# A change to a kernel

A Trainium2 kernel in raw Bass. Each change is traced through the code before it is run; then its result is given, and at the end why.

## The inputs

The reference program's inputs, by name, type and shape:

~~~text
L0_attn_X: float32 [2, 1024, 128]
L0_attn_Wq: float32 [16, 128, 128]
L0_attn_bq: float32 [16, 128]
L0_attn_Wk: float32 [16, 128, 128]
L0_attn_bk: float32 [16, 128]
L0_attn_Wv: float32 [16, 128, 64]
L0_attn_bv: float32 [16, 64]
L0_attn_Wo: float32 [1024, 128]
L0_attn_bo: float32 [128]
L0_attn_gamma: float32 [128]
L0_attn_beta: float32 [128]
L0_attn_lam: float32 []
L0_ffn_index_b: int32 [256]
L0_ffn_index_t: int32 [256]
L0_ffn_sw1: float32 [64, 128]
L0_ffn_sb1: float32 [64]
L0_ffn_sw2: float32 [64, 128]
L0_ffn_sb2: float32 [64]
L0_ffn_sw3: float32 [128, 64]
L0_ffn_sb3: float32 [128]
L0_ffn_s_ln_g: float32 [64]
L0_ffn_s_ln_b: float32 [64]
L0_ffn_sg_w: float32 [1, 128]
L0_ffn_sg_b: float32 [1]
L0_ffn_eg_w: float32 [8, 128]
L0_ffn_eg_b: float32 [8]
L0_ffn_exp_bias: float32 [8]
L0_ffn_ew1: float32 [8, 64, 128]
L0_ffn_eb1: float32 [8, 64]
L0_ffn_ew2: float32 [8, 64, 128]
L0_ffn_eb2: float32 [8, 64]
L0_ffn_ew3: float32 [8, 128, 64]
L0_ffn_eb3: float32 [8, 128]
L0_ffn_sel_ln_g: float32 [64]
L0_ffn_sel_ln_b: float32 [64]
L1_attn_wq_w: float32 [128, 128]
L1_attn_wq_b: float32 [128]
L1_attn_wk_w: float32 [128, 128]
L1_attn_wk_b: float32 [128]
L1_attn_wv_w: float32 [128, 128]
L1_attn_wv_b: float32 [128]
L1_attn_wo_w: float32 [128, 128]
L1_attn_wo_b: float32 [128]
L1_ffn_W_r: float32 [128, 128]
L1_ffn_W_k: float32 [128, 128]
L1_ffn_W_v: float32 [128, 128]
L1_ffn_mu_r: float32 [128]
L1_ffn_mu_k: float32 [128]
~~~

## The kernel

This version passes the check below. Parts that the changes do not touch are left out, as marked.

~~~python
import concourse.bass as bass
from concourse import mybir
from contextlib import ExitStack
F32 = mybir.dt.float32
F16 = mybir.dt.float16
I32 = mybir.dt.int32
ALU = mybir.AluOpType
ACT = mybir.ActivationFunctionType
AX = mybir.AxisListType
B, T, E = 2, 1024, 128
NT = T // 128
TT = B * NT
N = B * T
HF = 512
H0, D0 = 16, 64
H1, D1 = 16, 8
G1 = 4
NX, HE = 8, 64
M = 256
EPS = 1e-5
# ... lines 21 to 24 left out
def two_layers(nc, a, out):
    ctx = ExitStack()
    with ctx:
        def sb(name, shape, dt=F32):
            return ctx.enter_context(nc.sbuf_tensor(name, shape, dt))
        def sem(name):
            return ctx.enter_context(nc.semaphore(name))
        PS = ctx.enter_context(nc.psum_tensor("PS", [128, 8, 512], F32))
        OT, MISC = PS[:, 6, :], PS[:, 7, :]
        TRB = PS[:, 6, :]
        x = sb("x", [128, TT, E])
        xT = sb("xT", [128, N])
        t1 = sb("t1", [128, TT, E])
        t2 = sb("t2", [128, TT, E])
        t3 = sb("t3", [128, TT, E])
        yT = sb("yT", [128, N])
        ering = sb("ering", [128, 8, 2, HF])
        eflat = ering[:, :, :, :].rearrange("p a b c -> p (a b c)")
# ... lines 43 to 49 left out
        wk_s = sb("wk_s", [128, 128])
        wv_s = sb("wv_s", [128, 2, D0])
        wq_raw = sb("wq_raw", [128, 128])
        wo_s = sb("wo_s", [128, E])
        ident = sb("ident", [128, 128])
        ident16 = sb("ident16", [128, 128], F16)
        ones = sb("ones", [128, 64])
        wt = sb("wt", [128, 8, 128])
        SW12T, WQT, WKT, WVT, WOT, WRT, WCT, WVV = range(8)
        ew1T = sb("ew1T", [128, NX * HE])
        ew2T = sb("ew2T", [128, NX * HE])
        ew3T = sb("ew3T", [HE, NX, E])
        small = sb("small", [128, 320])
        sw3T, gwT = small[0:HE, 0:128], small[:, 128:137]
        bqk = small[:, 256:304].rearrange("p (h i) -> p h i", i=3)
        bv_b = sb("bv_b", [128, H0 * D0])
        gam_b = sb("gam_b", [128, E])
        bet_b = sb("bet_b", [128, E])
        sb12_b = sb("sb12_b", [128, 2 * HE])
        sb3_b = sb("sb3_b", [128, E])
        eb1_b = sb("eb1_b", [128, NX * HE])
        eb2_b = sb("eb2_b", [128, NX * HE])
        selg_b = sb("selg_b", [128, HE])
        selb_b = sb("selb_b", [128, HE])
        xb_b = sb("xb_b", [128, NX])
        gb_b = sb("gb_b", [128, 1 + NX])
        wvb_b = sb("wvb_b", [128, E])
        eb3 = sb("eb3", [NX, E])
        cols = sb("cols", [128, 16])
        BO, WOB, MUR, MUK, SLG, SLB, LAM, ZERO, PIDX, OMR, OMK = range(11)
        ib_b = sb("ib_b", [128, 2, M], I32)
        icol = sb("icol", [128, 2, 2], I32)
# ... lines 82 to 88 left out
        mv = sb("mv", [128, TT, 2])
# ... lines 90 to 93 left out
        rstd = sb("rstd", [128, TT])
        var = sb("var", [128, 2, TT])
        row = sb("row", [1, 10, 128])
        pcol = sb("pcol", [128, 18])
        bias1 = sb("bias1", [1, 2, 128])
# ... lines 99 to 105 left out
        gt = sb("gt", [128, 2, 48])
        def flat(t):
            return t[:, :, :].rearrange("p a b -> p (a b)")
        def r16(lo, n):
            return region[:, lo:lo + n]
        QT = [r16(b * 2048, 2048).rearrange("p (s t) -> p s t", s=2) for b in range(2)]
        QX = [r16(4096 + b * 2048, 2048).rearrange("p (s t) -> p s t", s=2) for b in range(2)]
        KT = [r16(8192 + b * 2048, 2048).rearrange("p (g s t) -> p g s t", g=2, s=2) for b in range(2)]
        E1 = [eflat[:, i * T:i * T + T] for i in range(4)]
        E2 = [eflat[:, (4 + i) * T:(4 + i) * T + T] for i in range(4)]
        PT = [[v.rearrange("p (k q) -> p k q", k=4) for v in pair] for pair in (
            (flat(t2), flat(t3)), (flat(va), acc[:, :, :, :].rearrange("p b s t -> p (b s t)")),
            (r16(16384, 4096).bitcast(F32), r16(20480, 4096).bitcast(F32)))]
# ... lines 119 to 124 stand in the diff
        QN = r16(0, 8192).rearrange("p (g t) -> p g t", g=G1)
        KN = r16(8192, 8192).rearrange("p (g t) -> p g t", g=G1)
        QZ = [[t[:, :].bitcast(F16).rearrange("p (g t) -> p g t", g=2) for t in (flat(t1), flat(t2))],
              [r16(16384 + i * 4096, 4096).rearrange("p (g t) -> p g t", g=2) for i in range(2)]]
# ... lines 129 to 135 stand in the diff
        s_ld_wk = sem("s_ld_wk")
        s_ld_wv = sem("s_ld_wv")
        s_ld_wo = sem("s_ld_wo")
        s_ident_ok = sem("s_ident_ok")
# ... lines 140 to 145 stand in the diff
        s_xt_mm = sem("s_xt_mm")
        s_xt_ev = sem("s_xt_ev")
        s_yinit = sem("s_yinit")
# ... lines 149 to 159 left out
        s_on_ok = sem("s_on_ok")
        s_y_mm = sem("s_y_mm")
        s_y_ok = sem("s_y_ok")
        s_khi_ok = sem("s_khi_ok")
        s_klo_ok = sem("s_klo_ok")
# ... lines 165 to 170 left out
        s_v_ev = sem("s_v_ev")
# ... lines 172 to 215 left out
        s_exps1 = sem("s_exps1")
        s_pv1 = sem("s_pv1")
# ... lines 218 to 228 left out
        s_stv_ok = sem("s_stv_ok")
        s_os1_ok = sem("s_os1_ok")
# ... lines 231 to 235 left out
        s_var_ok = sem("s_var_ok")
        s_root_ok = sem("s_root_ok")
# ... lines 238 to 257 left out
            def link(ins):
                count[0] += 1
                ins.then_inc(done, 1)
                eng.wait_ge(done, count[0])
            return link
        block = ctx.enter_context(nc.Block())
        last0 = 2 * H0
# ... lines 265 to 269 left out
        Y_PAIR, Q_PAIR = 2, 0
        def at_least(eng, done, count):
            if not isinstance(count, int) or count > 0:
                eng.wait_ge(done, count)
        last1 = 2 * G1
        def turns1(u):
            return 2 * (u % 3)
        def bc(name, n):
            return a[name].rearrange("(o n) -> o n", o=1).to_broadcast([128, n])
        def glu(t):
            return t[:, :, 0:HE], t[:, :, HE:2 * HE]
# ... lines 281 to 341 stand in the diff
                    sp.wait_ge(s_rb_dma[(n - 1) % 2][half], 16 * ((n - 1) // 2 + 1))
                sp.dma_start(scr[half].rearrange("(p t) -> p t", t=4), rr[:, n % 2, 0, 4 * half:4 * half + 4]).then_inc(s_row_dma, 16)
                sp.wait_ge(s_row_dma, 16 * (2 * n + half + 1))
# ... lines 345 to 353 left out
            for n in range(-1, last0 + 1):
# ... lines 355 to 365 left out
                if own and b == 0 and h + 1 < H0:
                    sp.wait_ge(s_k0_mm, 2 * (n + 2))
                    sp.dma_start(wk_s[:, :], a["L0_attn_Wk"][h + 1]).then_inc(s_ld_wk, 16)
                if own and n % 4 == 2 and n + 2 < last0:
# ... lines 370 to 377 stand in the diff
            sp.wait_ge(s_b1_ok, 2)
# ... lines 379 to 430 left out
        def _(pool):
            P = nc.gpsimd
            link = chained(pool, s_pool_chain)
            for idt in (ident, ident16):
                link(P.memset(idt[:, :], 0.0))
# ... lines 436 to 445 stand in the diff
                    pool.wait_ge(s_q_mm, 2 * h)
                P.tensor_scalar(wq_s[:, :], wq_raw[:, :], SCALE0, 1.0, ALU.mult, ALU.mult).then_inc(s_wqs_ok, 1)
            def subtract(n, s):
# ... lines 449 to 455 left out
            for n in range(last0):
                h, b = divmod(n, 2)
                for s in range(8):
# ... lines 459 to 464 stand in the diff
            link(P.tensor_copy(fi, ib_b[:, :, :]))
# ... lines 466 to 489 left out
            P.memset(cols[:, ZERO:ZERO + 1], 0.0).then_inc(s_b1_ok, 1)
# ... lines 491 to 497 stand in the diff
            def weigh1(hf):
# ... lines 499 to 511 left out
            def add_out1(hf):
                n, qh = divmod(hf, 2)
                at = slice(n % 2 * T + qh * HF, n % 2 * T + qh * HF + HF)
# ... lines 515 to 518 left out
            P.memset(region[:, 16384:24576], 0.0).then_inc(s_zero_ok, 1)
            pool.wait_ge(s_x3_ok, TT)
            P.memset(flat(t2), 0.0).then_inc(s_zero_ok, 1)
# ... lines 522 to 528 stand in the diff
                if n + 1 < last1:
# ... lines 530 to 538 left out
        @block.scalar
# ... lines 540 to 562 stand in the diff
                act.wait_ge(s_max, u + 1)
# ... lines 564 to 568 left out
            def keep_t(n, s, i):
                half = s // 4
# ... lines 571 to 574 left out
                A.activation(PT[(2 * n + half) % 3][i][:, :, (s % 4) * 128:(s % 4) * 128 + 128],
                             TRB.rearrange("p (k q) -> p k q", k=4), ACT.Copy).then_inc(s_tr_ev, 1)
            def high_k(m, part):
# ... lines 578 to 584 stand in the diff
                at_least(act, s_fill, 16 * (m - 1))
                A.activation(QT[m % 2][:, 0, :], PS[:, Q_PAIR:Q_PAIR + 2, :].rearrange("p a b -> p (a b)"),
                             ACT.Identity, bias=bqk[:, m // 2, 0:1]).then_inc(s_qhi_ok, 1)
            for n in range(-1, last0 + 1):
                prv, own, nxt = n >= 1, 0 <= n < last0, n + 1 < last0
# ... lines 590 to 602 stand in the diff
                    if own:
# ... lines 604 to 630 left out
            for i in range(32):
# ... lines 632 to 636 left out
                    act.wait_ge(s_pcol_ok, 1)
# ... lines 638 to 644 stand in the diff
            def ct_copy1(i):
# ... lines 646 to 654 left out
            for n in range(-1, last1 + 1):
                for t in range(32):
                    if 0 <= n < last1:
# ... lines 658 to 672 stand in the diff
                    if t == 15 and n >= 1:
# ... lines 674 to 688 left out
        def _(dve):
            V = nc.vector
# ... lines 691 to 718 stand in the diff
                dve.wait_ge(s_fill, u + 1)
                V.tensor_reduce(nmx[:, 2 * s + p:2 * s + p + 1], PS[:, bank:bank + 2, :].rearrange("p a b -> p (a b)"),
                                AX.X, ALU.max, negate=True).then_inc(s_max, 1)
            def weigh(n, b, s):
                q = 8 * n + s
                dve.wait_ge(s_exp, 2 * q + 2)
                V.reciprocal(rr[:, b, :, s], sums[:, s, :]).then_inc(s_rr_ok, 1)
                dve.wait_ge(s_rr_ok, q + 1)
                V.tensor_scalar(rho[:, s:s + 1], sums[:, s, 0:1], rr[:, b, 1, s:s + 1], cols[:, LAM:LAM + 1], ALU.mult,
# ... lines 728 to 734 stand in the diff
                V.scalar_tensor_tensor(out=QT[m % 2][:, 1, :], in0=PS[:, Q_PAIR:Q_PAIR + 2, :].rearrange("p a b -> p (a b)"),
                                       scalar=bqk[:, m // 2, 0:1], in1=QT[m % 2][:, 0, :], op0=ALU.add,
                                       op1=ALU.subtract).then_inc(s_qlo_ok, 1)
            def normalise(n):
# ... lines 739 to 742 left out
                V.tensor_tensor(on[:, :].rearrange("p (t q) -> p t q", t=4), MISC.rearrange("p (t q) -> p t q", t=4),
                                RB[n % 2][:, :].rearrange("p (q t) -> p t q", t=4), ALU.mult).then_inc(s_on_ok, 1)
# ... lines 745 to 754 stand in the diff
                p, b, i = v // 4, v // 2 % 2, v % 2
# ... lines 756 to 761 stand in the diff
            for n in range(-1, last0 + 1):
                prv, own, nxt = n >= 1, 0 <= n < last0, n + 1 < last0
                for s in range(8):
                    if s == 7 and prv:
                        normalise(n - 1)
                    if s == 0 and 1 <= n <= last0 - 2:
# ... lines 768 to 787 stand in the diff
# ... lines 788 to 1005 left out
            for i in range(4):
# ... lines 1007 to 1012 left out
                V.tensor_tensor(t3f[:, 512 * i:512 * i + 512], t2f[:, 512 * i:512 * i + 512],
                                x[:, 4 * i:4 * i + 4, :].rearrange("p a b -> p (a b)"),
                                ALU.add).then_inc(s_o_ok, 1)
        @block.tensor
        def _(pe):
# ... lines 1018 to 1051 stand in the diff
                u = 16 * n + v
                bank = ring(v)
                if v == 0:
# ... lines 1055 to 1060 stand in the diff
                    pe.wait_ge(s_qlo_ok, n + 2)
# ... lines 1062 to 1102 left out
            def project_q(m):
                pe.wait_ge(s_wqs_ok, m // 2 + 1)
                if m >= 1:
                    pe.wait_ge(s_exp, 16 * (m - 1) + 3)
                for i in range(2):
                    at = m % 2 * T + i * HF
                    mm = MM(PS[:, Q_PAIR + i, :], wq_s[:, :], xT[:, at:at + HF], start=True, stop=True)
# ... lines 1110 to 1135 stand in the diff
                            start=True, stop=True)
                mm.then_inc(s_v_mm, 1)
            for n in range(-1, last0 + 1):
                prv, own, nxt = n >= 1, 0 <= n < last0, n + 1 < last0
                for s in range(8):
                    later = own if s >= 3 else prv
                    m = n if s >= 3 else n - 1
                    if own:
# ... lines 1144 to 1151 stand in the diff
                            if nxt:
                                pe.wait_ge(s_klo_ok, 2 * (n + 2))
# ... lines 1154 to 1156 left out
                    if own:
# ... lines 1158 to 1172 stand in the diff
            def tiles(done, op):
# ... lines 1174 to 1277 left out
            def maxima1(m, t):
# ... lines 1279 to 1285 left out
                at = turns1(2 * c)
                k0 = b * T + kh * HF
                for i in range(2):
                    r = slice(64 * i, 64 * i + 64)
# ... lines 1290 to 1307 stand in the diff
                for q in range(4):
# ... lines 1309 to 1313 left out
            for n in range(-1, last1 + 1):
                own, nxt = 0 <= n < last1, n + 1 < last1
# ... lines 1316 to 1326 stand in the diff
                    if t == 14 and n >= 1:
# ... lines 1328 to 1356 left out
            def o_tile(i):
# ... lines 1358 to 1370 stand in the diff
    import concourse.bacc as _bacc
# ... lines 1372 to 1383 left out
~~~

## The check

Each version is built for the chip and then run in the instruction-level simulator with its race detector on. The run must end, and the outputs must be finite and agree with the reference within bounds. A version can fail by a data race, a semaphore race, a deadlock, NaN or inf, wrong values, a read of memory that it has not written, or a refusal by the build. The simulator fills memory that was never written with NaN and refuses most reads of bytes that still belong to an earlier tile.

## Change 1, to the kernel above

~~~diff
--- before.py
+++ after.py
@@ -119,6 +119,7 @@
         VS = [v.rearrange("p (k c) -> p k c", k=4) for v in (
             vslot[:, 0:4, :].rearrange("p k c -> p (k c)"), vslot[:, 4:8, :].rearrange("p k c -> p (k c)"),
             r16(12288, 1024).bitcast(F32), r16(13312, 1024).bitcast(F32), r16(14336, 1024).bitcast(F32))]
+        rawf = r16(16384, 8192).bitcast(F32)
         RB = (osb, rcp)
         scr = nc.dram_tensor("scr", [2, HF], F32, kind="Internal").ap()
         scr1 = nc.dram_tensor("scr1", [4 * HF], F32, kind="Internal").ap()
@@ -129,7 +130,9 @@
         hs1 = eflat[:, 2 * HF:3 * HF].bitcast(F16).rearrange("p (i c) -> p i c", i=2)
         vst = acc[:, :, :, :].rearrange("p b s t -> p b (s t)").rearrange(
             "p b (k j c) -> p b k j c", k=NT, j=G1)
-        s_ld_x = sem("s_ld_x")
+        s_ld_x = [sem(f"s_ld_x{i}") for i in range(2)]
+        s_ld_b = sem("s_ld_b")
+        s_ld_l0 = sem("s_ld_l0")
         s_ld_w = sem("s_ld_w")
         s_ld_c = sem("s_ld_c")
         s_ld_wq = sem("s_ld_wq")
@@ -140,6 +143,8 @@
         s_ones_ok = sem("s_ones_ok")
         s_dve_chain = sem("s_dve_chain")
         s_pool_chain = sem("s_pool_chain")
+        s_bias_mm = sem("s_bias_mm")
+        s_bias_ev = sem("s_bias_ev")
         s_wprep_mm = sem("s_wprep_mm")
         s_wprep_ev = sem("s_wprep_ev")
         s_xn_ok = sem("s_xn_ok")
@@ -281,61 +286,66 @@
         @block.sync
         def _(sp):
             xv = a["L0_attn_X"].rearrange("b (k p) e -> p (b k) e", p=128)
-            for i in range(4):
-                sp.dma_start(x[:, 4 * i:4 * i + 4, :], xv[:, 4 * i:4 * i + 4, :]).then_inc(s_ld_x, 16)
-            sp.dma_start(eflat[0:16, 2900:3028], a["L0_attn_bq"]).then_inc(s_ld_w, 16)
-            for k in range(4):
-                sp.dma_start(eflat[0:16, 3028 + 64 * k:3092 + 64 * k],
-                             a["L0_attn_bk"][:, 64 * (k // 2):64 * (k // 2) + 64]).then_inc(s_ld_w, 16)
+            def load_x(i):
+                sp.dma_start(x[:, 4 * i:4 * i + 4, :], xv[:, 4 * i:4 * i + 4, :]).then_inc(s_ld_x[i // 2], 16)
+            def col(i, nme, done, n=128, lo=0):
+                sp.dma_start(cols[lo:lo + n, i:i + 1], a[nme].rearrange("(p o) -> p o", o=1)).then_inc(done, 16)
+            def raw(i):
+                return rawf[:, 128 * i:128 * i + 128]
+            load_x(0)
+            load_x(1)
             sp.dma_start(wq_raw[:, :], a["L0_attn_Wq"][0]).then_inc(s_ld_wq, 16)
+            sp.dma_start(rawf[0:16, 2900:3028], a["L0_attn_bq"]).then_inc(s_ld_b, 16)
+            for k in range(2):
+                sp.dma_start(rawf[0:16, 3028 + 128 * k:3156 + 128 * k].rearrange("h (c d) -> h c d", c=2),
+                             a["L0_attn_bk"][:, 64 * k:64 * k + 64].unsqueeze(1).to_broadcast([16, 2, 64])).then_inc(s_ld_b, 16)
             sp.dma_start(wk_s[:, :], a["L0_attn_Wk"][0]).then_inc(s_ld_wk, 16)
+            load_x(2)
+            load_x(3)
+            sp.dma_start(cols[:, LAM:LAM + 1], a["L0_attn_lam"].rearrange("(o n) -> o n", o=1).to_broadcast([128, 1])).then_inc(s_ld_l0, 16)
             sp.dma_start(wv_s[:, :, :], a["L0_attn_Wv"][0:2].rearrange("h e d -> e h d")).then_inc(s_ld_wv, 16)
-            for k in range(2):
-                sp.dma_start(wo_s[64 * k:64 * k + 64, :], a["L0_attn_Wo"][0:D0, :]).then_inc(s_ld_wo, 16)
-            def raw(i):
-                return eflat[:, 128 * i:128 * i + 128]
-            sp.dma_start(raw(0)[0:64, :], a["L0_ffn_sw1"]).then_inc(s_ld_w, 16)
-            sp.dma_start(raw(0)[64:128, :], a["L0_ffn_sw2"]).then_inc(s_ld_w, 16)
-            for i, nme in enumerate(("L1_attn_wq_w", "L1_attn_wk_w", "L1_attn_wv_w", "L1_attn_wo_w",
-                                     "L1_ffn_W_r", "L1_ffn_W_k", "L1_ffn_W_v")):
-                sp.dma_start(raw(1 + i), a[nme]).then_inc(s_ld_w, 16)
-            sp.dma_start(raw(8)[0:1, :], a["L0_ffn_sg_w"]).then_inc(s_ld_w, 16)
-            sp.dma_start(raw(8)[1:9, :], a["L0_ffn_eg_w"]).then_inc(s_ld_w, 16)
-            for i, nme in ((9, "L0_ffn_ew1"), (13, "L0_ffn_ew2")):
-                sp.dma_start(eflat[:, 128 * i:128 * i + 512].rearrange("p (k d) -> p k d", k=4), a[nme].rearrange("(k e) h d -> (e h) k d", k=4)).then_inc(s_ld_w, 16)
-            sp.dma_start(eflat[:, 2304:2816].rearrange("p (e h) -> p e h", e=NX), a["L0_ffn_ew3"].rearrange("e d h -> d e h")).then_inc(s_ld_w, 16)
-            sp.dma_start(eflat[:, 2816:2880], a["L0_ffn_sw3"]).then_inc(s_ld_w, 16)
-            def col(i, nme, n=128, lo=0):
-                sp.dma_start(cols[lo:lo + n, i:i + 1], a[nme].rearrange("(p o) -> p o", o=1)).then_inc(s_ld_c, 16)
-            col(BO, "L0_attn_bo")
-            col(WOB, "L1_attn_wo_b")
-            col(MUR, "L1_ffn_mu_r")
-            col(MUK, "L1_ffn_mu_k")
-            col(SLG, "L0_ffn_s_ln_g", HE)
-            col(SLB, "L0_ffn_s_ln_b", HE)
-            sp.dma_start(cols[:, LAM:LAM + 1], a["L0_attn_lam"].rearrange("(o n) -> o n", o=1).to_broadcast([128, 1])).then_inc(s_ld_c, 16)
-            sp.dma_start(bv_b[:, :], a["L0_attn_bv"].rearrange("h (o d) -> o (h d)", o=1).to_broadcast([128, H0 * D0])).then_inc(s_ld_c, 16)
-            sp.dma_start(gam_b[:, :], bc("L0_attn_gamma", E)).then_inc(s_ld_c, 16)
-            sp.dma_start(bet_b[:, :], bc("L0_attn_beta", E)).then_inc(s_ld_c, 16)
-            sp.dma_start(sb12_b[:, 0:HE], bc("L0_ffn_sb1", HE)).then_inc(s_ld_c, 16)
-            sp.dma_start(sb12_b[:, HE:2 * HE], bc("L0_ffn_sb2", HE)).then_inc(s_ld_c, 16)
-            sp.dma_start(sb3_b[:, :], bc("L0_ffn_sb3", E)).then_inc(s_ld_c, 16)
-            sp.dma_start(eb1_b[:, :], a["L0_ffn_eb1"].rearrange("e (o h) -> o (e h)", o=1).to_broadcast([128, NX * HE])).then_inc(s_ld_c, 16)
-            sp.dma_start(eb2_b[:, :], a["L0_ffn_eb2"].rearrange("e (o h) -> o (e h)", o=1).to_broadcast([128, NX * HE])).then_inc(s_ld_c, 16)
-            sp.dma_start(selg_b[:, :], bc("L0_ffn_sel_ln_g", HE)).then_inc(s_ld_c, 16)
-            sp.dma_start(selb_b[:, :], bc("L0_ffn_sel_ln_b", HE)).then_inc(s_ld_c, 16)
-            sp.dma_start(xb_b[:, :], bc("L0_ffn_exp_bias", NX)).then_inc(s_ld_c, 16)
-            sp.dma_start(gb_b[:, 0:1], bc("L0_ffn_sg_b", 1)).then_inc(s_ld_c, 16)
-            sp.dma_start(gb_b[:, 1:9], bc("L0_ffn_eg_b", NX)).then_inc(s_ld_c, 16)
-            sp.dma_start(wvb_b[:, :], bc("L1_attn_wv_b", E)).then_inc(s_ld_c, 16)
-            sp.dma_start(eb3[:, :], a["L0_ffn_eb3"]).then_inc(s_ld_c, 16)
-            sp.dma_start(ib_b[:, 0, :], bc("L0_ffn_index_b", M)).then_inc(s_ld_c, 16)
-            sp.dma_start(ib_b[:, 1, :], bc("L0_ffn_index_t", M)).then_inc(s_ld_c, 16)
-            for i, nme in enumerate(("L0_ffn_index_b", "L0_ffn_index_t")):
+            def load_weights():
+                sp.dma_start(raw(0)[0:64, :], a["L0_ffn_sw1"]).then_inc(s_ld_w, 16)
+                sp.dma_start(raw(0)[64:128, :], a["L0_ffn_sw2"]).then_inc(s_ld_w, 16)
+                for i, nme in enumerate(("L1_attn_wq_w", "L1_attn_wk_w", "L1_attn_wv_w", "L1_attn_wo_w",
+                                         "L1_ffn_W_r", "L1_ffn_W_k", "L1_ffn_W_v")):
+                    sp.dma_start(raw(1 + i), a[nme]).then_inc(s_ld_w, 16)
+                sp.dma_start(raw(8)[0:1, :], a["L0_ffn_sg_w"]).then_inc(s_ld_w, 16)
+                sp.dma_start(raw(8)[1:9, :], a["L0_ffn_eg_w"]).then_inc(s_ld_w, 16)
+                for i, nme in ((9, "L0_ffn_ew1"), (13, "L0_ffn_ew2")):
+                    sp.dma_start(rawf[:, 128 * i:128 * i + 512].rearrange("p (k d) -> p k d", k=4), a[nme].rearrange("(k e) h d -> (e h) k d", k=4)).then_inc(s_ld_w, 16)
+                sp.dma_start(rawf[:, 2304:2816].rearrange("p (e h) -> p e h", e=NX), a["L0_ffn_ew3"].rearrange("e d h -> d e h")).then_inc(s_ld_w, 16)
+                sp.dma_start(rawf[:, 2816:2880], a["L0_ffn_sw3"]).then_inc(s_ld_w, 16)
+            def load_rest():
                 for k in range(2):
-                    sp.dma_start(icol[:, i, k:k + 1], a[nme][k * 128:k * 128 + 128].rearrange("(p o) -> p o", o=1)).then_inc(s_ld_c, 16)
-            sp.dma_start(bias1[0:1, 0, :], a["L1_attn_wq_b"].rearrange("(o n) -> o n", o=1)).then_inc(s_ld_c, 16)
-            sp.dma_start(bias1[0:1, 1, :], a["L1_attn_wk_b"].rearrange("(o n) -> o n", o=1)).then_inc(s_ld_c, 16)
+                    sp.dma_start(wo_s[64 * k:64 * k + 64, :], a["L0_attn_Wo"][0:D0, :]).then_inc(s_ld_wo, 16)
+                col(BO, "L0_attn_bo", s_ld_l0)
+                col(WOB, "L1_attn_wo_b", s_ld_c)
+                col(MUR, "L1_ffn_mu_r", s_ld_c)
+                col(MUK, "L1_ffn_mu_k", s_ld_c)
+                col(SLG, "L0_ffn_s_ln_g", s_ld_c, HE)
+                col(SLB, "L0_ffn_s_ln_b", s_ld_c, HE)
+                sp.dma_start(gam_b[:, :], bc("L0_attn_gamma", E)).then_inc(s_ld_c, 16)
+                sp.dma_start(bet_b[:, :], bc("L0_attn_beta", E)).then_inc(s_ld_c, 16)
+                sp.dma_start(sb12_b[:, 0:HE], bc("L0_ffn_sb1", HE)).then_inc(s_ld_c, 16)
+                sp.dma_start(sb12_b[:, HE:2 * HE], bc("L0_ffn_sb2", HE)).then_inc(s_ld_c, 16)
+                sp.dma_start(sb3_b[:, :], bc("L0_ffn_sb3", E)).then_inc(s_ld_c, 16)
+                sp.dma_start(eb1_b[:, :], a["L0_ffn_eb1"].rearrange("e (o h) -> o (e h)", o=1).to_broadcast([128, NX * HE])).then_inc(s_ld_c, 16)
+                sp.dma_start(eb2_b[:, :], a["L0_ffn_eb2"].rearrange("e (o h) -> o (e h)", o=1).to_broadcast([128, NX * HE])).then_inc(s_ld_c, 16)
+                sp.dma_start(selg_b[:, :], bc("L0_ffn_sel_ln_g", HE)).then_inc(s_ld_c, 16)
+                sp.dma_start(selb_b[:, :], bc("L0_ffn_sel_ln_b", HE)).then_inc(s_ld_c, 16)
+                sp.dma_start(xb_b[:, :], bc("L0_ffn_exp_bias", NX)).then_inc(s_ld_c, 16)
+                sp.dma_start(gb_b[:, 0:1], bc("L0_ffn_sg_b", 1)).then_inc(s_ld_c, 16)
+                sp.dma_start(gb_b[:, 1:9], bc("L0_ffn_eg_b", NX)).then_inc(s_ld_c, 16)
+                sp.dma_start(wvb_b[:, :], bc("L1_attn_wv_b", E)).then_inc(s_ld_c, 16)
+                sp.dma_start(eb3[:, :], a["L0_ffn_eb3"]).then_inc(s_ld_c, 16)
+                sp.dma_start(ib_b[:, 0, :], bc("L0_ffn_index_b", M)).then_inc(s_ld_c, 16)
+                sp.dma_start(ib_b[:, 1, :], bc("L0_ffn_index_t", M)).then_inc(s_ld_c, 16)
+                for i, nme in enumerate(("L0_ffn_index_b", "L0_ffn_index_t")):
+                    for k in range(2):
+                        sp.dma_start(icol[:, i, k:k + 1], a[nme][k * 128:k * 128 + 128].rearrange("(p o) -> p o", o=1)).then_inc(s_ld_c, 16)
+                sp.dma_start(bias1[0:1, 0, :], a["L1_attn_wq_b"].rearrange("(o n) -> o n", o=1)).then_inc(s_ld_c, 16)
+                sp.dma_start(bias1[0:1, 1, :], a["L1_attn_wk_b"].rearrange("(o n) -> o n", o=1)).then_inc(s_ld_c, 16)
             def spread_r(n, half):
                 sp.wait_ge(s_rr_ok, 8 * n + 4 * half + 4)
                 if n >= 1:
@@ -370,8 +380,13 @@
                     sp.wait_ge(s_v_mm, n + 2)
                     sp.dma_start(wv_s[:, :, :], a["L0_attn_Wv"][(n + 2) // 2:(n + 2) // 2 + 2].rearrange(
                         "h e d -> e h d")).then_inc(s_ld_wv, 16)
+                if n == -1:
+                    load_weights()
                 if n + 1 < last0:
                     swap_q(n + 1)
+                if n == -1:
+                    sp.dma_start(bv_b[:, :], a["L0_attn_bv"].rearrange("h (o d) -> o (h d)", o=1).to_broadcast([128, H0 * D0])).then_inc(s_ld_l0, 16)
+                    load_rest()
                 if own:
                     spread_r(n, 0)
             sp.wait_ge(s_wprep_ev, 3)
@@ -436,10 +451,6 @@
                 P.affine_select(out=idt[:, :], in_=idt[:, :], compare_op=ALU.not_equal, fill=1.0, base=0,
                                 pattern=[[-1, 128]], channel_multiplier=1).then_inc(s_ident_ok, 1)
             P.memset(ones[:, :], 1.0).then_inc(s_ones_ok, 1)
-            pool.wait_ge(s_ones_ok, 1)
-            link(P.memset(yT[:, :], 0.0))
-            pool.wait_ge(s_ld_c, 16 * N_CONST)
-            P.tensor_scalar(yT[:, :], yT[:, :], cols[:, BO:BO + 1], None, ALU.add).then_inc(s_yinit, 1)
             def scale_q(h):
                 pool.wait_ge(s_ld_wq, 16 * (h + 1))
                 if h > 0:
@@ -459,6 +470,7 @@
                     subtract(n, s)
                     if s == 6 and b == 0 and h + 1 < H0:
                         scale_q(h + 1)
+            pool.wait_ge(s_ld_c, 16 * N_CONST)
             pool.wait_ge(s_pv_mm, last0)
             fi = t3[:, 0:4, :].rearrange("p a c -> p (a c)").rearrange("p (k m) -> p k m", k=2)
             fc = t3[:, 4, 0:4].rearrange("p (k m) -> p k m", k=2)
@@ -491,7 +503,7 @@
             def keep_v1(n):
                 g, b = divmod(n, 2)
                 if n >= 2:
-                    pool.wait_ge(s_pv1, 8 * (n - 1))
+                    pool.wait_ge(s_pv1, 30 * (n - 1))
                 pool.wait_ge(s_v1_ev, 1)
                 P.tensor_copy(vst[:, b, :, :, 0:8], va[:, b * NT:b * NT + NT, 32 * g:32 * g + 32].rearrange(
                     "p k (j d) -> p k j d", j=4)).then_inc(s_stv_ok, 1)
@@ -522,7 +534,7 @@
             pool.wait_ge(s_x3t_mm, 4)
             pool.wait_ge(s_msk_ok, 2)
             P.memset(flat(t1), 0.0).then_inc(s_zero_ok, 1)
-            pool.wait_ge(s_yinit, 2)
+            pool.wait_ge(s_yinit, 1)
             for n in range(-1, last1 + 1):
                 if 0 <= n < last1:
                     parts1(2 * n + 1)
@@ -540,23 +552,29 @@
         def _(act):
             A = nc.scalar
             roots = [0]
-            def root():
+            def root(lo=0, hi=TT):
                 roots[0] += 1
                 act.wait_ge(s_var_ok, roots[0])
-                A.activation(var[:, 1, :], var[:, 0, :], ACT.Sqrt).then_inc(s_root_ok, 1)
-            root()
-            act.wait_ge(s_wprep_mm, 1)
+                A.activation(var[:, 1, lo:hi], var[:, 0, lo:hi], ACT.Sqrt).then_inc(s_root_ok, 1)
+            def keep_x(i, bank):
+                act.wait_ge(s_xt_mm, i + 1)
+                A.activation(xT[:, 512 * i:512 * i + 512], PS[:, bank, :], ACT.Copy).then_inc(s_xt_ev, 1)
+            def keep_w(i):
+                act.wait_ge(s_wprep_mm, i + 1)
+                if i == 0:
+                    A.activation(sw3T, MISC[0:64, 0:128], ACT.Copy)
+                    A.activation(gwT, MISC[:, 128:137], ACT.Copy).then_inc(s_wprep_ev, 1)
+                    return
+                dst, np = WPREP(wt, ew1T, ew2T, ew3T)[i - 1]
+                A.activation(dst, MISC[0:np, :], ACT.Copy).then_inc(s_wprep_ev, 1)
+            act.wait_ge(s_bias_mm, 1)
             A.activation(bqk[:, :, 0], PS[:, 4, 256:272], ACT.Copy, scale=SCALE0)
             A.activation(bqk[:, :, 1], PS[:, 4, 288:304], ACT.Copy)
-            A.activation(bqk[:, :, 2], PS[:, 4, 320:336], ACT.Copy)
-            A.activation(sw3T, PS[0:64, 4, 0:128], ACT.Copy)
-            A.activation(gwT, PS[:, 4, 128:137], ACT.Copy).then_inc(s_wprep_ev, 1)
-            for i in range(4):
-                act.wait_ge(s_xt_mm, i + 1)
-                A.activation(xT[:, 512 * i:512 * i + 512], PS[:, i, :], ACT.Copy).then_inc(s_xt_ev, 1)
-            for i, (bank, dst, np) in enumerate(WPREP(wt, ew1T, ew2T, ew3T)):
-                act.wait_ge(s_wprep_mm, i + 2)
-                A.activation(dst, PS[0:np, bank, :], ACT.Copy).then_inc(s_wprep_ev, 1)
+            A.activation(bqk[:, :, 2], PS[:, 4, 320:336], ACT.Copy).then_inc(s_bias_ev, 1)
+            root(0, NT)
+            keep_x(0, 0)
+            keep_x(1, 1)
+            root(NT, TT)
             def exponent(n, s, p):
                 u = 16 * n + 2 * s + p
                 bank = ring(2 * s + p)
@@ -578,7 +596,7 @@
                 act.wait_ge(s_k0_mm, 2 * m + part + 1)
                 if part == 0:
                     at_least(act, s_fill, 16 * (m - 1))
-                A.activation(KT[m % 2][:, part, 0, :], MISC, ACT.Identity,
+                A.activation(KT[m % 2][:, part, 0, :], PS[:, 2, :] if (m, part) == (0, 1) else MISC, ACT.Identity,
                              bias=bqk[:, m // 2, 1 + part:2 + part]).then_inc(s_khi_ok, 1)
             def high_q(m):
                 act.wait_ge(s_q_mm, m + 1)
@@ -590,13 +608,26 @@
                 for s in range(8):
                     later = own if s >= 3 else prv
                     m = n if s >= 3 else n - 1
-                    if s in (1, 2) and nxt:
+                    if s in (1, 2) and nxt and own:
                         high_k(n + 1, s - 1)
+                    if s == 2 and n == -1:
+                        act.wait_ge(s_bias_ev, 1)
+                        high_q(0)
+                        high_k(0, 0)
+                        high_k(0, 1)
+                        A.activation(gt[:, 0, 0:1], bqk[:, 0, 0:1], ACT.Exp)
+                    if s == 0 and n == 0:
+                        keep_x(2, 6)
+                        keep_x(3, 3)
+                    if 3 <= s < 7 and n == 0:
+                        keep_w(2 * s - 6)
                     if later:
                         keep_t(m, (s + 5) % 8, 0)
                     if own:
                         exponent(n, s, 0)
-                    if s == 2 and nxt:
+                    if 3 <= s < 6 and n == 0:
+                        keep_w(2 * s - 5)
+                    if s == 2 and nxt and own:
                         high_q(n + 1)
                     if later:
                         keep_t(m, (s + 5) % 8, 1)
@@ -638,7 +669,7 @@
                 A.activation(hs1[:, i % 2, :], PS[:, 4 + i % 4, :], ACT.Identity, scale=pcol[:, 8 + qk:9 + qk],
                              bias=pcol[:, 10 + 4 * qk + g:11 + 4 * qk + g]).then_inc(s_p1_x, 1)
             def copy_out1(hf):
-                act.wait_ge(s_pv1, 4 * (hf + 1))
+                act.wait_ge(s_pv1, 15 * (hf + 1))
                 if hf > 0:
                     act.wait_ge(s_on1_ok, hf)
                 A.activation(osb[:, :], OT, ACT.Copy).then_inc(s_os1_ok, 1)
@@ -658,15 +689,15 @@
                         c = 32 * n + t
                         act.wait_ge(s_scores1, c + 1)
                         if c >= 8:
-                            act.wait_ge(s_pv1, (c - 8) // 4 + 1)
+                            act.wait_ge(s_pv1, 15 * ((c - 8) // 16) + 2 * ((c - 8) % 16 // 2) + 1)
                         at = turns1(64 * (n + 1) + 2 * t + 1)
                         A.activation(ering[:, c % 8, :, :], PS[:, at:at + 2, :], ACT.Exp,
                                      scale=SCALE1).then_inc(s_exps1, 1)
-                    if t == 2 and n >= 1:
+                    if t == 3 and n >= 1:
                         copy_out1(2 * n - 1)
-                    if t == 3 and 0 <= n < last1:
+                    if t == 4 and 0 <= n < last1:
                         ct_copy1(2 * n + 1)
-                    if t == 18 and 0 <= n < last1:
+                    if t == 19 and 0 <= n < last1:
                         copy_out1(2 * n)
                     if t == 19 and n + 1 < last1:
                         ct_copy1(2 * (n + 1))
@@ -691,28 +722,32 @@
             link = chained(dve, s_dve_chain)
             A3 = lambda ap, n: ap.unsqueeze(1).to_broadcast([128, n, ap.shape[1]])
             B3 = lambda ap, w: ap.unsqueeze(2).to_broadcast([128, ap.shape[1], w])
-            def stats(tile):
-                for i in range(TT):
+            def stats(tile, lo=0, hi=TT):
+                for i in range(lo, hi):
                     ins = V.bn_stats(st6[:, i, :], tile(i))
                 link(ins)
-                for i in range(TT):
+                for i in range(lo, hi):
                     ins = V.bn_aggr(mv[:, i, :], st6[:, i, :])
                 link(ins)
-                V.tensor_scalar(var[:, 0, :], mv[:, :, 1], EPS, None, ALU.add).then_inc(s_var_ok, 1)
+                V.tensor_scalar(var[:, 0, lo:hi], mv[:, lo:hi, 1], EPS, None, ALU.add).then_inc(s_var_ok, 1)
                 norms[0] += 1
                 dve.wait_ge(s_root_ok, norms[0])
-                link(V.reciprocal(rstd[:, :], var[:, 1, :]))
-                link(V.tensor_tensor(var[:, 1, :], rstd[:, :], rstd[:, :], ALU.mult))
-                link(V.tensor_tensor(var[:, 1, :], var[:, 1, :], var[:, 0, :], ALU.mult))
-                link(V.tensor_scalar(var[:, 1, :], var[:, 1, :], -0.5, 1.5, ALU.mult, ALU.add))
-                link(V.tensor_tensor(rstd[:, :], rstd[:, :], var[:, 1, :], ALU.mult))
+                r, v0, v1 = rstd[:, lo:hi], var[:, 0, lo:hi], var[:, 1, lo:hi]
+                link(V.reciprocal(r, v1))
+                link(V.tensor_tensor(v1, r, r, ALU.mult))
+                link(V.tensor_tensor(v1, v1, v0, ALU.mult))
+                link(V.tensor_scalar(v1, v1, -0.5, 1.5, ALU.mult, ALU.add))
+                link(V.tensor_tensor(r, r, v1, ALU.mult))
+            def norm_x(lo):
+                for i in range(lo, lo + NT):
+                    V.tensor_scalar(t1[:, i, :], x[:, i, :], mv[:, i, 0:1], rstd[:, i:i + 1], ALU.subtract,
+                                    ALU.mult).then_inc(s_xn_ok, 1)
             norms = [0]
-            dve.wait_ge(s_ld_x, 64)
-            stats(lambda i: x[:, i, :])
-            for i in range(TT):
-                V.tensor_scalar(t1[:, i, :], x[:, i, :], mv[:, i, 0:1], rstd[:, i:i + 1], ALU.subtract,
-                                ALU.mult).then_inc(s_xn_ok, 1)
-            dve.wait_ge(s_ld_c, 16 * N_CONST)
+            dve.wait_ge(s_ld_x[0], 32)
+            stats(lambda i: x[:, i, :], 0, NT)
+            norm_x(0)
+            dve.wait_ge(s_ld_x[1], 32)
+            stats(lambda i: x[:, i, :], NT, TT)
             def maximum(n, s, p):
                 u = 16 * n + 2 * s + p
                 bank = ring(2 * s + p)
@@ -728,7 +763,8 @@
                                 ALU.mult).then_inc(s_rho_ok, 1)
             def low_k(m, part):
                 dve.wait_ge(s_khi_ok, 2 * m + part + 1)
-                V.scalar_tensor_tensor(out=KT[m % 2][:, part, 1, :], in0=MISC, scalar=bqk[:, m // 2, 1 + part:2 + part],
+                V.scalar_tensor_tensor(out=KT[m % 2][:, part, 1, :],
+                                       in0=PS[:, 2, :] if (m, part) == (0, 1) else MISC, scalar=bqk[:, m // 2, 1 + part:2 + part],
                                        in1=KT[m % 2][:, part, 0, :], op0=ALU.add, op1=ALU.subtract).then_inc(s_klo_ok, 1)
             def low_q(m):
                 dve.wait_ge(s_qhi_ok, m + 1)
@@ -745,10 +781,12 @@
             def add_out(n):
                 at = slice(n % 2 * T, n % 2 * T + T)
                 dve.wait_ge(s_y_mm, n + 1)
-                if n == 0:
-                    dve.wait_ge(s_yinit, 1)
-                if n >= 2:
-                    dve.wait_ge(s_y_ok, n - 1)
+                if n < 2:
+                    dve.wait_ge(s_ld_l0, 48)
+                    V.tensor_scalar(yT[:, at], PS[:, Y_PAIR:Y_PAIR + 2, :].rearrange("p a b -> p (a b)"),
+                                    cols[:, BO:BO + 1], None, ALU.add).then_inc(s_y_ok, 1)
+                    return
+                dve.wait_ge(s_y_ok, n - 1)
                 V.tensor_tensor(yT[:, at], yT[:, at], PS[:, Y_PAIR:Y_PAIR + 2, :].rearrange("p a b -> p (a b)"),
                                 ALU.add).then_inc(s_y_ok, 1)
             def keep_v(v):
@@ -756,6 +794,8 @@
                 dve.wait_ge(s_v_mm, v + 1)
                 if v >= 4:
                     at_least(dve, s_pv_mm, v - 2)
+                elif v == 0:
+                    dve.wait_ge(s_ld_l0, 48)
                 V.tensor_tensor(v_slot(p, b, i), MISC.rearrange("p (k d) -> p k d", k=4),
                                 bv_b[:, 128 * p:128 * p + 128].unsqueeze(1).to_broadcast([128, 4, 128]),
                                 ALU.add).then_inc(s_v_ev, 1)
@@ -768,20 +808,30 @@
                         keep_v(n + 1)
                     if own:
                         maximum(n, s, 0)
+                    if n == 0 and s == 1:
+                        dve.wait_ge(s_ld_l0, 48)
+                    if n == 0 and s == 7:
+                        keep_v(0)
                     if own if s else prv:
                         weigh(n if s else n - 1, (n if s else n - 1) % 2, (s + 7) % 8)
                     if s == 0 and n >= 2:
                         add_out(n - 2)
-                    if s in (1, 2) and nxt:
+                    if s in (1, 2) and nxt and own:
                         low_k(n + 1, s - 1)
+                    if s == 2 and n == -1:
+                        dve.wait_ge(s_bias_ev, 1)
+                        low_q(0)
+                        low_k(0, 0)
+                        low_k(0, 1)
+                        norm_x(NT)
                     if own:
                         maximum(n, s, 1)
-                    if s == 2 and nxt:
+                    if s == 2 and nxt and own:
                         low_q(n + 1)
-                    if s == 7 and n == -1:
-                        keep_v(0)
+                    if s == 7 and n == 0:
                         keep_v(1)
             add_out(last0 - 1)
+            dve.wait_ge(s_ld_c, 16 * N_CONST)
             link(V.tensor_scalar(gam_b[:, :], gam_b[:, :], OUT_SCALE, None, ALU.mult))
             link(V.tensor_scalar(bet_b[:, :], bet_b[:, :], OUT_SCALE, None, ALU.mult))
             link(V.tensor_tensor(x[:, :, :], x[:, :, :], A3(bet_b[:, :], TT), ALU.add))
@@ -1018,34 +1068,34 @@
             MM = nc.tensor.matmul
             TR = nc.tensor.transpose
             pe.wait_ge(s_ident_ok, 2)
-            pe.wait_ge(s_ld_w, 16 * N_W)
-            TR(PS[:, 4, 256:272], eflat[0:16, 2900:3028], ident[0:16, 0:16])
-            TR(PS[:, 4, 288:304], eflat[0:16, 3028:3156], ident[0:16, 0:16])
-            TR(PS[:, 4, 320:336], eflat[0:16, 3156:3284], ident[0:16, 0:16])
-            TR(PS[0:64, 4, 0:128], eflat[:, 2816:2880], ident[:, :])
-            TR(PS[:, 4, 128:137], eflat[0:9, 1024:1152], ident[0:9, 0:9]).then_inc(s_wprep_mm, 1)
-            for i in range(TT):
-                pe.wait_ge(s_xn_ok, i + 1)
-                mm = TR(PS[:, i // 4, (i % 4) * 128:(i % 4) * 128 + 128], t1[:, i, :], ident[:, :])
-                if i % 4 == 3:
-                    mm.then_inc(s_xt_mm, 1)
-            raw = [[0, 1, 2, 3], [4, 5, 6, 7], [9, 10, 11, 12], [13, 14, 15, 16]]
-            for i in range(6):
-                bank = (5, 6, 7, 0, 1, 2)[i]
-                if bank < 3:
-                    pe.wait_ge(s_xt_ev, bank + 1)
+            pe.wait_ge(s_ld_b, 48)
+            TR(PS[:, 4, 256:272], rawf[0:16, 2900:3028], ident[0:16, 0:16])
+            TR(PS[:, 4, 288:304], rawf[0:16, 3028:3156], ident[0:16, 0:16])
+            TR(PS[:, 4, 320:336], rawf[0:16, 3156:3284], ident[0:16, 0:16]).then_inc(s_bias_mm, 1)
+            def turn_x(i, bank):
+                for k in range(4):
+                    pe.wait_ge(s_xn_ok, 4 * i + k + 1)
+                    mm = TR(PS[:, bank, k * 128:k * 128 + 128], t1[:, 4 * i + k, :], ident[:, :])
+                mm.then_inc(s_xt_mm, 1)
+            def turn_w(i):
+                if i == 0:
+                    pe.wait_ge(s_ld_w, 16 * N_W)
+                    pe.wait_ge(s_klo_ok, 4)
+                    TR(MISC[0:64, 0:128], rawf[:, 2816:2880], ident[:, :])
+                    TR(MISC[:, 128:137], rawf[0:9, 1024:1152], ident[0:9, 0:9]).then_inc(s_wprep_mm, 1)
+                    return
+                pe.wait_ge(s_wprep_ev, i)
                 for j in range(4):
-                    if i < 4:
-                        src = eflat[:, 128 * raw[i][j]:128 * raw[i][j] + 128]
-                        mm = TR(PS[:, bank, 128 * j:128 * j + 128], src, ident[:, :])
+                    if i <= 4:
+                        at = 128 * ([0, 1, 2, 3], [4, 5, 6, 7], [9, 10, 11, 12], [13, 14, 15, 16])[i - 1][j]
+                        mm = TR(MISC[:, 128 * j:128 * j + 128], rawf[:, at:at + 128], ident[:, :])
                     else:
-                        e = (i - 4) * 4 + j
-                        mm = TR(PS[0:64, bank, 128 * j:128 * j + 128], eflat[:, 2304 + 64 * e:2304 + 64 * e + 64],
-                                ident[:, :])
+                        e = (i - 5) * 4 + j
+                        mm = TR(MISC[0:64, 128 * j:128 * j + 128], rawf[:, 2304 + 64 * e:2304 + 64 * e + 64], ident[:, :])
                 mm.then_inc(s_wprep_mm, 1)
-            pe.wait_ge(s_wprep_ev, 7)
-            pe.wait_ge(s_xt_ev, 4)
-            pe.wait_ge(s_ones_ok, 1)
+            turn_x(0, 0)
+            turn_x(1, 1)
+            pe.wait_ge(s_xt_ev, 2)
             def scores(n, s, p):
                 b = n % 2
                 v = 2 * s + p
@@ -1055,6 +1105,10 @@
                     pe.wait_ge(s_klo_ok, 2 * (n + 1))
                     pe.wait_ge(s_qlo_ok, n + 1)
                     pe.wait_ge(s_qx_dma, 32 * (n + 1))
+                if n == 0 and v == 1:
+                    pe.wait_ge(s_bias_ev, 1)
+                if n == 0 and v == 3:
+                    pe.wait_ge(s_xt_ev, 4)
                 if v == 3 and n >= 2:
                     pe.wait_ge(s_y_ok, n - 1)
                 elif v == 7 and n + 1 < last0:
@@ -1110,26 +1164,32 @@
                 mm.then_inc(s_q_mm, 1)
             def project_k(m, part):
                 pe.wait_ge(s_ld_wk, 16 * (m // 2 + 1))
-                if part == 1:
+                dst = MISC
+                if (m, part) == (0, 1):
+                    dst = PS[:, 2, :]
+                elif part == 1:
                     pe.wait_ge(s_klo_ok, 2 * m + 1)
-                elif m >= 1:
-                    pe.wait_ge(s_v_ev, min(m + 1, last0))
+                elif m == 1:
+                    pe.wait_ge(s_klo_ok, 2)
+                    pe.wait_ge(s_xt_ev, 4)
+                elif m >= 2:
+                    pe.wait_ge(s_v_ev, m + 1)
                     at_least(pe, s_on_ok, m - 2)
                 for c in range(2):
                     at = m % 2 * T + c * HF
-                    mm = MM(MISC[64 * c:64 * c + 64, :], wk_s[:, 64 * part:64 * part + 64], xT[:, at:at + HF],
+                    mm = MM(dst[64 * c:64 * c + 64, :], wk_s[:, 64 * part:64 * part + 64], xT[:, at:at + HF],
                             start=True, stop=True)
                 mm.then_inc(s_k0_mm, 1)
             def project_v(v):
                 p, b, i = v // 4, v // 2 % 2, v % 2
                 pe.wait_ge(s_ld_wv, 16 * (p + 1))
                 if v == 0:
-                    pe.wait_ge(s_klo_ok, 2)
-                elif v == 1:
-                    pe.wait_ge(s_v_ev, 1)
+                    pe.wait_ge(s_wprep_ev, 7)
+                elif v <= 2:
+                    pe.wait_ge(s_v_ev, v)
                 else:
-                    at_least(pe, s_on_ok, v - 2)
-                    pe.wait_ge(s_klo_ok, 2 * min(v, last0))
+                    pe.wait_ge(s_on_ok, v - 2)
+                    pe.wait_ge(s_klo_ok, 2 * v)
                 for j in range(4):
                     at = b * T + (4 * i + j) * 128
                     mm = MM(MISC[:, j * 128:j * 128 + 128], xT[:, at:at + 128], wv_s[:, :, :].rearrange("p h d -> p (h d)"),
@@ -1144,8 +1204,19 @@
                         scores(n, s, 0)
                     if s == 0 and n >= 2:
                         to_out(n - 2)
-                    if s == 2 and nxt:
+                    if s == 0 and n == -1:
+                        project_q(0)
+                        project_k(0, 0)
+                        project_k(0, 1)
+                    if s == 0 and n == 0:
+                        pe.wait_ge(s_bias_ev, 1)
+                        turn_x(2, 6)
+                    if s == 2 and nxt and own:
                         project_q(n + 1)
+                    if 3 <= s < 6 and n == 0:
+                        turn_w(2 * s - 5)
+                    if s == 6 and n == 0:
+                        project_v(0)
                     if 3 <= s < 7 and prv:
                         if s == 3:
                             at_least(pe, s_on_ok, n - 1)
@@ -1158,15 +1229,18 @@
                         scores(n, s, 1)
                     if later:
                         turn(m, (s + 5) % 8, 1)
-                    if s in (0, 1) and nxt:
+                    if s == 0 and n == 0:
+                        turn_x(3, 3)
+                    if s in (0, 1) and nxt and own:
                         project_k(n + 1, s)
+                    if 2 <= s < 6 and n == 0:
+                        turn_w(2 * s - 4)
+                    if s == 6 and n == 0:
+                        project_v(1)
                     if 3 <= s < 7 and prv:
                         values(n - 1, 2 * s - 5)
                     if s == 7 and 0 <= n <= last0 - 3:
                         project_v(n + 2)
-                    if s == 7 and n == -1:
-                        project_v(0)
-                        project_v(1)
             to_out(last0 - 1)
             def spot(i, base=0, rows=128, w=128):
                 return PS[0:rows, base + i // 4, (i % 4) * 128:(i % 4) * 128 + w]
@@ -1290,18 +1364,18 @@
                     mm = MM(PS[:, at + i, :], QZ[hp][g // 2][r, g % 2, b * T + qt * 128:b * T + qt * 128 + 128],
                             KN[r, g, k0:k0 + HF], start=True, stop=True)
                 mm.then_inc(s_max1, 1)
-            def values1(n, j):
-                qh, k0 = divmod(2 * j, 8)
-                if j == 0:
-                    pe.wait_ge(s_stv_ok, n + 1)
-                if k0 == 0 and 2 * n + qh > 0:
-                    pe.wait_ge(s_os1_ok, 2 * n + qh)
-                pe.wait_ge(s_exps1, 32 * n + 4 * j + 4)
-                for k in (k0, k0 + 1):
-                    for i in range(4):
-                        c = 32 * n + 16 * qh + 2 * k + i % 2
-                        mm = MM(OT[32 * i:32 * i + 32, :], vst[:, n % 2, k, i, :], ering[:, c % 8, i // 2, :],
-                                start=(k == 0), stop=(k == 7))
+            def values1(n, qh, k, half):
+                if k == 0:
+                    if qh == 0:
+                        pe.wait_ge(s_stv_ok, n + 1)
+                    if 2 * n + qh > 0:
+                        pe.wait_ge(s_os1_ok, 2 * n + qh)
+                pe.wait_ge(s_exps1, 32 * n + 16 * qh + 2 * k + 2)
+                at = slice(256 * half, 256 * half + (HF if k == 0 else 256))
+                for i in range(4):
+                    c = 16 * qh + 2 * k + i % 2
+                    mm = MM(OT[32 * i:32 * i + 32, at], vst[:, n % 2, k, i, :], ering[:, c % 8, i // 2, at],
+                            start=(k == 0), stop=(k == 7 and half == 1))
                 mm.then_inc(s_pv1, 1)
             def spread1(hf):
                 pe.wait_ge(s_c_ok1, hf + 1)
@@ -1316,11 +1390,13 @@
                 for t in range(32):
                     if nxt:
                         maxima1(n + 1, t)
-                    if t == 1 and n >= 1:
-                        values1(n - 1, 7)
-                    if t % 4 == 1 and t > 1 and own:
-                        values1(n, t // 4 - 1)
-                    if t == 3 and own:
+                    if t < 3 and n >= 1:
+                        values1(n - 1, 1, (t + 13) // 2, (t + 13) % 2)
+                    if t % 16 == 4 and own:
+                        values1(n, t // 16, 0, 0)
+                    if (5 <= t < 19 or t > 20) and own:
+                        values1(n, t // 20, (t - 16 * (t // 20) - 3) // 2, (t - 3) % 2)
+                    if t == 4 and own:
                         if n >= 1:
                             pe.wait_ge(s_yc1_ok, 2 * n - 1)
                         spread1(2 * n + 1)
@@ -1358,13 +1434,12 @@
                 pe.wait_ge(s_k2_ok, i // 4 + 1)
                 return MM(spot(i), tok(yT, i), wt[:, WVV, :], start=True, stop=True)
             tiles(s_o_mm, o_tile)
-N_CONST = 30
-N_W = 20
+N_CONST = 27
+N_W = 15
 def WPREP(wt, ew1T, ew2T, ew3T):
     half = [ew3T[:, 4 * i:4 * i + 4, :].rearrange("p e d -> p (e d)") for i in range(2)]
-    return [(5, wt[:, 0:4, :].rearrange("p a b -> p (a b)"), 128),
-            (6, wt[:, 4:8, :].rearrange("p a b -> p (a b)"), 128),
-            (7, ew1T[:, :], 128), (0, ew2T[:, :], 128), (1, half[0], HE), (2, half[1], HE)]
+    return [(wt[:, 0:4, :].rearrange("p a b -> p (a b)"), 128), (wt[:, 4:8, :].rearrange("p a b -> p (a b)"), 128),
+            (ew1T[:, :], 128), (ew2T[:, :], 128), (half[0], HE), (half[1], HE)]
 OUT_SHAPE = (B, T, E)
 def kernel(**inputs):
     import numpy as _np
~~~

### Trace

1. Hunks, in order.
- `rawf`: fp32 view of `region` columns 16384 to 24575.
- Semaphores: `s_ld_x` becomes two; `s_ld_b`, `s_ld_l0`, `s_bias_mm`, `s_bias_ev` are new.
- SP: loads reordered; raw weights go to `rawf` instead of `eflat`; `load_weights`, the `bv_b` load and `load_rest` move to n = -1.
- Pool: `yT` fill removed; `s_ld_c` wait moved; `s_pv1` and `s_yinit` counts changed.
- ACT: `root(lo, hi)`, `keep_x`, `keep_w`; first K/Q evacuation at n = -1, s = 2; layer-1 slots shifted.
- DVE: `stats` in halves, `norm_x`, `add_out` for n < 2, and `keep_v(0)`, `keep_v(1)` moved to n = 0, s = 7.
- PE: `turn_x`, `turn_w` through MISC (bank 7) and banks 0, 1, 6, 3; `project_v(0)`, `project_v(1)` moved to n = 0, s = 6; `values1` split into 15 calls per half.
- Constants 27 and 15; `WPREP` without banks.

2. Load counts. `load_weights`: 2 + 7 + 2 + 2 + 1 + 1 = 15 = `N_W`. `s_ld_c`: 5 columns, gam/bet 7, sb12 9, sb3 10, eb1/eb2 12, selg/selb 14, xb 15, gb 17, wvb 18, eb3 19, ib 21, icol 25, bias1 27 = `N_CONST`. `s_ld_l0`: LAM, bv, BO, so 48. `s_ld_b`: 1 + 2, so 48. Each `s_ld_x[i]` gets 32. All waits ask for the full sum, which is what the Trainium skill's DMA page requires before data counts as landed. Closed.

3. Does `rawf` meet `PT[2]`, the same bytes? `keep_t` picks `PT[(2 * n + half) % 3]`: n = 0 gives 0 and 1; n = 1, half 0 gives 2, at n = 1, s = 3. The last `rawf` read is `turn_w(6)` at n = 0, s = 5, and ACT's `keep_w(6)` waits `s_wprep_mm` 7 before any such `keep_t`. Closed.

4. Startup, halves. DVE `stats` 0..7 needs `s_root_ok` 1, from `root(0, NT)`. Then `norm_x(0)` feeds `turn_x(0, 0)` and `turn_x(1, 1)`, ACT keeps both, and `root(NT, TT)` waits `s_var_ok` 2 from the second `stats`. DVE waits for these two `keep_x` calls only through `root(NT, TT)`, which stands behind them on ACT; from DVE they need only `norm_x(0)`, issued before that wait. No cycle.

5. Startup banks. `project_q(0)` writes banks 0 and 1 after `pe.wait_ge(s_xt_ev, 2)`; `project_k(0, 0)` bank 7; `project_k(0, 1)` bank 2. `low_q` and `low_k` read after `s_qhi_ok` and `s_khi_ok`, so ACT and DVE do not read one of these banks together. `scores(0, 0, 0)` waits `s_klo_ok` 2 and `s_qlo_ok` 1. The bias bank 4 is guarded by `pe.wait_ge(s_bias_ev, 1)` at v = 1. `turn_x(2, 6)` and `turn_x(3, 3)` are drained before v = 3 by `pe.wait_ge(s_xt_ev, 4)`. The body of `ring` is left out.

6. `turn_w` at n = 0. PE: i = 0 at s = 2 after `s_klo_ok` 4; i = 1, 2 at s = 3; 3, 4 at s = 4; 5, 6 at s = 5. ACT: 0, 1 at s = 3; 2, 3 at s = 4; 4, 5 at s = 5; 6 at the start of s = 6. `turn_w(2)` waits `s_wprep_ev` 2, from `keep_w(1)`, which sits after `exponent(0, 3, 0)`; that exponent needs v = 6, already issued by PE. The sequence advances to `s_wprep_ev` 7.

7. `project_v(0)` at PE n = 0, s = 6 sits between `scores(0, 6, 0)` and `scores(0, 6, 1)`. It waits `s_wprep_ev` 7, supplied by ACT's `keep_w(6)` before `exponent(0, 6, 0)`. It runs, and `s_v_mm` becomes 1.

8. Who frees MISC for `project_v(1)`? PE issues it at the end of s = 6, after `scores(0, 6, 1)`. For v = 1 the branch is `elif v <= 2: pe.wait_ge(s_v_ev, v)`, so it needs `s_v_ev` 1. The increment is in `keep_v(0)` on DVE. That call is placed:
`if own: maximum(n, s, 0)`
`if n == 0 and s == 7: keep_v(0)`
So DVE must first pass `maximum(0, 7, 0)`. There u = 16·0 + 2·7 + 0 = 14, and `dve.wait_ge(s_fill, u + 1)` asks for 15.

9. Can `s_fill` reach 15? `scores` numbers its calls by `u = 16 * n + v`, and the consumers count one fill per call (`s_fill` u + 1, and 16 per n in `at_least(act, s_fill, 16 * (m - 1))`). The increment line itself is left out. When PE reaches `project_v(1)` it has issued v = 0 to 13, fourteen fills. The fifteenth is `scores(0, 7, 0)`, at the head of s = 7, after `project_v(1)` on the same queue. The Trainium skill has TensorE matmuls start and complete in program order; only weight loads are pulled ahead, so v = 14 cannot pass the blocked matmul or its wait.

10. Is there another source for `s_v_ev` 1? `keep_v(1)` comes later, at the end of DVE s = 7. The DVE lines for n = -1 that formerly held `keep_v(0)` and `keep_v(1)` are removed. The `keep_v(n + 1)` call needs n >= 1. So PE waits on DVE's `keep_v(0)`, DVE waits on PE's v = 14, and the cycle is closed. ACT then stops too, at the latest at `exponent(0, 7, 0)`, which needs `s_max` 15.

11. Remaining places. `add_out(0)` and `add_out(1)` write the two halves of `yT` whole after `s_ld_l0` 48; the `yT` memset is not missed. Pool's first read of `ib_b` is behind its `s_ld_c` wait. LAM is waited for before the first `weigh`. SP issues the last `s_ld_l0` loads after `swap_q(0)`, which precedes scores, so this wait does not join the cycle.

12. `values1`: qh = 0 takes t = 4 (k = 0, full width), then t = 5..18 give k 1..7, halves 0, 1: 15 calls. qh = 1 takes t = 20, 21..31 (k up to 6, half 0), then t = 0, 1, 2 of the next n: (6,1), (7,0), (7,1). Also 15. The ACT release 15·j + 2k + 1 is the second half of step k, or the full-width call at k = 0. `keep_v1`'s 30·(n - 1) covers pair n - 2. `copy_out1` at t = 3 and 19 follows the last calls at t = 2 and 18. Closed.

13. Weighing: the printed startup writes and bank handoffs are ordered, and nothing printed is an illegal operand. The fault of steps 8 to 10 does not depend on timing: PE holds at `s_v_ev` 1 before v = 14 while DVE holds at `s_fill` 15 before `keep_v(0)`. It is met in the first head pass, long before any output. The forecast is a deadlock; an unseen race found earlier is the smaller possibility.

Verdict before the run: it deadlocks (chance of passing: 4 in 100).

### Result

The version deadlocked.

~~~text
DeadlockException: Deadlock detected!
simulate(): machine quiescent with 37 timeline(s) still parked — deadlock:
  core 0 I-10359: parked on SemWait { wait: SyncWait { sync_type: semaphore, id: 144, ant_name: Some("s_v_ev"), wait_mode: sem_ge_imm, wait_value: Some(1), wait_reg: None }, receive_overhead_ns: 29 }
  core 0 I-1099: parked on SemWait { wait: SyncWait { sync_type: semaphore, id: 127, ant_name: Some("s_rho_ok"), wait_mode: sem_ge_imm, wait_value: Some(7), wait_reg: None }, receive_overhead_ns: 35 }
  core 0 I-124: parked on SemWait { wait: SyncWait { sync_type: semaphore, id: 126, ant_name: Some("s_rr_ok"), wait_mode: sem_ge_imm, wait_value: Some(8), wait_reg: None }, receive_overhead_ns: 0 }
[cut]
~~~

## Trying a fix

Steps 8 to 10 found it. The first parked line, on `s_v_ev` 1, is `project_v(1)`'s wait at s = 6; the parked `s_rho_ok` 7 and `s_rr_ok` 8 follow, since `weigh(0, 0, 6)` stands behind `keep_v(0)` in DVE's s = 7. The print is cut.

~~~diff
--- before.py
+++ after.py
@@ -811,5 +811,5 @@
                     if n == 0 and s == 1:
                         dve.wait_ge(s_ld_l0, 48)
-                    if n == 0 and s == 7:
+                    if n == 0 and s == 6:
                         keep_v(0)
                     if own if s else prv:
~~~

`keep_v(0)` now follows `maximum(0, 6, 0)`. It needs only `project_v(0)`, which PE issues after v = 12 and which waits for `keep_w(6)`, ahead of ACT's `exponent(0, 6, 0)`. So `s_v_ev` reaches 1 before v = 14 is needed. `keep_v(1)` stays after v = 15 and before the need of `project_v(2)`. The remaining risk is a second fault in later left-out lines, or a race at the moved startup banks, that the deadlock hid. Chance of passing: 77 in 100.

The patched version passed the check.

The run confirms that moving `keep_v(0)` alone frees the whole program; a chip run was not made. The patch cures the fault. DVE now waits for `project_v(0)` before `weigh(0, 0, 5)`, which gives up some freedom there. By the printed waits, moving `project_v(1)` on PE to s = 7, after v = 14 and ahead of `project_v(2)`, would break the cycle too; that was not run. The parked `s_rr_ok` 8 needs one call more than the one the try names: `weigh(0, 0, 6)` gives 7, and 8 comes from `weigh(0, 0, 7)` at n = 1, s = 0, behind it on the same queue.

## Why change 1 failed

The deciding rule comes from the code: a queue must not wait for an increment whose producer waits for work behind that wait. Before the change both projections and both evacuations stood at n = -1, s = 7, where `own` is false and no `maximum` comes between. A chip would hang too: the Trainium skill's page "TensorE: Matmul & The Clock Gate" has matmuls stay in program order and VectorE strict FIFO.

The trace in hindsight. The forecast was right. Steps 8 to 10 decided it, and they hold. Step 9 inferred the `s_fill` increment, whose line is left out; the failing run's first parked wait and the pass of the patched version both support the inference. Step 5 left the body of `ring` open, and step 11 rests on `swap_q`, whose body is left out. The failing run got as far as the n = 0 pass, so the startup waits of steps 4 and 6 do release. The patched version keeps the printed `values1` counts of step 12 and the load counts of step 2 and passes, which agrees with their closing. No second fault showed.

To carry over. When a produce-and-evacuate pair moves from a prologue into a pipelined loop, list both queues' waits in order for that trip. Check that the evacuation precedes any consumer wait on work the producer issues after its own wait for that evacuation.
